# A change to a kernel

A Trainium2 kernel in raw Bass. Each change is traced through the code before it is run; then its result is given, and at the end why.

## The inputs

From the reference program:

~~~python
kernel_name = 'mk_adj_preln_d4_adj_r2_5a9217'
~~~

The reference program's inputs, by name, type and shape:

~~~text
x: float32 [2048, 128]
adj: float32 [2048, 2048]
L0_gnn_weight: float32 [128, 128]
L0_gnn_att_weight: float32 [4, 64]
L2_gnn_W: float32 [3, 128, 128]
L3_gnn_W: float32 [128, 128]
L3_gnn_a: float32 [1, 256]
~~~

## The kernel

This version passes the check below. Parts that the changes do not touch are left out, as marked.

~~~python
import math
import concourse.bass as bass
from concourse import mybir
from contextlib import ExitStack
F32 = mybir.dt.float32
F32R = mybir.dt.float32r
I32 = mybir.dt.int32
BF16 = mybir.dt.bfloat16
ALU = mybir.AluOpType
ACT = mybir.ActivationFunctionType
AX_X = mybir.AxisListType.X
P = 128
N = 2048
T = N // P
D = 128
# ... lines 16 to 26 left out
CHUNKS = ((0, 5), (5, 10), (10, 16))
NC = len(CHUNKS)
# ... lines 29 to 34 left out
def gnn_stack(nc, x, adj, w0, att0, w2, w3, a3, out):
    ctx = ExitStack()
    with ctx:
        def at(name, kb, shape, dt=F32):
            return nc.alloc_sbuf_tensor_at(name, shape, dt, offset=int((kb + LOW) * KB))
        def sem(name):
            return ctx.enter_context(nc.semaphore(name))
# ... lines 42 to 71 left out
        zc = [at(f"zc_{b}", B + 8 + 6 * b, [P, NC, H, P]) for b in range(4)]
        wc = [at(f"wc_{b}", B + 32 + 1.75 * b, [P, NC, WC]) for b in range(4)]
        ATc = [at(f"ATc_{b}", B + 39 + 0.75 * b, [P, NC, P], BF16) for b in range(2)]
# ... lines 75 to 110 left out
        Un = at("Un", 144, [P, T, D])
# ... lines 112 to 114 left out
        denc = [at(f"denc_{b}", 24 * b, [P, NC, N]) for b in range(2)]
# ... lines 116 to 125 left out
        um3 = at("um3", 203.375, [P, T])
        rp = at("rp", 203.5, [P, T, 2, 3], BF16)
        last3 = at("last3", 203.6875, [P, NC, 2])
        rest2 = at("rest2", 203.75, [P, T, 2])
        ATc3 = [at(f"ATc3_{b}", 196 + 1.5 * b, [P, NC, P]) for b in range(2)]
# ... lines 131 to 147 left out
        rc = [const(f"rc_{b}", [P, NC, 2]) for b in range(2)]
        mk = const("mk", [P, T])
        over3 = const("over3", [P, 1])
        dense3 = const("dense3", [P, 1], I32)
# ... lines 152 to 180 left out
        bank = [ctx.enter_context(nc.psum_tensor(f"bank{i}", [P, BANK], F32)) for i in range(8)]
# ... lines 182 to 205 left out
        pieces0_ready = sem("pieces0_ready")
        edge_bank = sem("edge_bank")
        some_ready = sem("some_ready")
        rank_bank = sem("rank_bank")
        iota_ready = sem("iota_ready")
        over_ready = sem("over_ready")
        over_bank = sem("over_bank")
        choice = sem("choice")
        g_ready = sem("g_ready")
        gathered = sem("gathered")
        w_copied = sem("w_copied")
        e_copied = sem("e_copied")
        exp0_ready = sem("exp0_ready")
        rows_ready = sem("rows_ready")
        rows_bank = sem("rows_bank")
        pc_ready = sem("pc_ready")
        pc_used = sem("pc_used")
        oc_copied = sem("oc_copied")
        rp_ready = sem("rp_ready")
        g3_ready = sem("g3_ready")
# ... lines 226 to 231 stand in the diff
        exp3_ready = sem("exp3_ready")
        qt_ready = sem("qt_ready")
        w3_ready = sem("w3_ready")
        ln_ready = sem("ln_ready")
        y_ready = sem("y_ready")
        t_ready = sem("t_ready")
        own3_ready = sem("own3_ready")
        yd_ready = sem("yd_ready")
        att3_ready = sem("att3_ready")
        att3_used = sem("att3_used")
        un3_kept = sem("un3_kept")
        ext_ready = sem("ext_ready")
        ext_bank = sem("ext_bank")
        guard_ready = sem("guard_ready")
        cur_ready = sem("cur_ready")
        uv_ready = sem("uv_ready")
        uv_free = sem("uv_free")
        p_ready = sem("p_ready")
        p_free = sem("p_free")
        oT_ready = sem("oT_ready")
# ... lines 252 to 260 left out
        acc_used = sem("acc_used")
        atr_ready = sem("atr_ready")
        xw_cur = sem("xw_cur")
        z_ready = sem("z_ready")
        den_ready = sem("den_ready")
        lo_ready = sem("lo_ready")
        num_bank = sem("num_bank")
        num_free = sem("num_free")
        dT_ready = sem("dT_ready")
        rec_ready = sem("rec_ready")
        att_ready = sem("att_ready")
        att_free = sem("att_free")
        u_bank = sem("u_bank")
        uT_ready = sem("uT_ready")
        u_turned = sem("u_turned")
        un_ready = sem("un_ready")
        pmax = sem("pmax")
        rec_seq = sem("rec_seq")
        act_seq = sem("act_seq")
        leaky_ready = sem("leaky_ready")
        dmax = sem("dmax")
        x_final = sem("x_final")
        passed = sem("passed")
# ... lines 284 to 290 stand in the diff
        def choose(engine, layer, by_slots, over_all):
            first = layer == 0
            engine.wait_ge(choice, 2 if first else 3)
            flag = engine.alloc_register(f"dense_{layer}_" + str(engine.engine).split(".")[-1])
            engine.reg_load(flag, (dense if first else dense3)[0:1, 0:1])
            with engine.If_ne(flag, 0):
                over_all()
            with engine.Else():
                by_slots()
        def sweep(engine, tile_step):
            for it in range(2):
                tile_step(it, it)
            with engine.Fori(1, HT - 1) as g:
                for b in range(2):
                    tile_step(2 * g + b, b)
            for it in range(T - 2, T):
                tile_step(it, it % 2)
        def within(it, ahead):
            return not isinstance(it, int) or 0 <= it + ahead < T
        def rounds(engine, lead, follow):
            lead(0, 0)
# ... lines 312 to 321 left out
        def steps(engine, lead, follow, turn=None):
# ... lines 323 to 338 left out
        def _(sp):
            sp.dma_start(X[:, :, :], x.rearrange("(t p) f -> p t f", p=P)).then_inc(x_loaded, 16)
            def load(it, b):
                sp.dma_start(a32[b][:, :], adj[bass.ds(it * P, P), :]).then_inc(a_loaded[b], 16)
# ... lines 343 to 355 left out
        def _(pool):
# ... lines 357 to 373 left out
            def diagonal(dst, col, n):
                if not isinstance(n, int) or n >= 2:
                    pool.wait_ge(bc_bank, n - 1)
                if not isinstance(n, int):
                    apart(pool)
                nc.gpsimd.tensor_tensor(dst[:, :].rearrange("p (t q) -> p t q", q=P),
                                        ident[:, :].unsqueeze(1).to_broadcast([P, 4, P]),
                                        col.unsqueeze(2).to_broadcast([P, 4, P]), ALU.mult).then_inc(diag_ready, 1)
# ... lines 382 to 387 left out
            for q in range(4):
                ts = slice(4 * q, 4 * q + 4)
                nc.gpsimd.tensor_tensor(rest0[:, :, 0:H * F1].rearrange("p t (h f) -> p t h f", f=F1), WH[:, ts, :, :],
                                        vcol[:, ts, :].unsqueeze(3).to_broadcast([P, 4, H, F1]),
                                        ALU.mult).then_inc(pieces0_ready, 1)
# ... lines 393 to 407 left out
            def over_all():
# ... lines 409 to 412 left out
                with pool.Fori(0, 2) as g:
                    for e in range(2):
                        h = 2 * g + e
                        pool.wait_ge(oT_ready, 4 * g + 2 * e + 2)
                        nc.gpsimd.tensor_copy(whc[e][:, :, :], WH[:, :, bass.ds(h, 1), :].rearrange("p t o f -> p t (o f)")).then_inc(cur_ready, 1)
                        nc.gpsimd.tensor_copy(cc[e][:, :], c1col[:, bass.ds(h, 1), :].rearrange("p o t -> p (o t)")).then_inc(cur_ready, 1)
                        nc.gpsimd.tensor_copy(cc2[e][:, :], c2col[:, bass.ds(h, 1), :].rearrange("p o t -> p (o t)")).then_inc(cur_ready, 1)
                        for half in range(2):
                            for k in range(4):
                                col = (pmcol, p2col)[k // 2]
                                t0 = HT * half + 4 * (k % 2)
                                diagonal(diag[k % 2], col[:, bass.ds(h, 1), t0:t0 + 4].rearrange("p o t -> p (o t)"),
                                         16 + 16 * g + 8 * e + 4 * half + k)
                pool.wait_ge(bc_bank, 48)
            def row_diagonals(it, b):
                pool.wait_ge(rows_bank, it + 1)
                if not isinstance(it, int):
                    apart(pool)
                nc.gpsimd.tensor_tensor(rows[b % 2][:, :, :], ident[:, :].unsqueeze(1).to_broadcast([P, H, P]),
                                        qcol[:, bass.ds(it, 1), :].rearrange("p o h -> p (o h)").unsqueeze(2)
                                        .to_broadcast([P, H, P]), ALU.mult).then_inc(rows_ready, 1)
# ... lines 434 to 464 left out
            def over_all3():
# ... lines 466 to 474 left out
                def z_step(jt, s=None):
                    for q in range(2):
                        if s is not None:
                            pool.wait_ge(lo_ready, 2 * s + q + 1)
                            if not isinstance(s, int):
                                apart(pool)
                        nc.gpsimd.tensor_tensor(zb[q][:, :, :],
                                                cB3[:, bass.ds(jt * P, P)].unsqueeze(1).to_broadcast([P, HT, P]),
                                                r3[:, HT * q:HT * q + HT].unsqueeze(2).to_broadcast([P, HT, P]),
                                                ALU.add).then_inc(z_ready, 1)
                def lo_step(s, jt, b):
# ... lines 486 to 490 left out
                    if isinstance(jt, int) and jt == T - 1:
# ... lines 492 to 495 left out
                def att_step(s, jt, b, half):
                    for c in range(2):
                        pool.wait_ge(rec_ready, 2 * s + c + 1)
                        nc.gpsimd.tensor_tensor(mx[c][:, :], dT[c][:, :], mx[c][:, :], ALU.mult).then_inc(att_ready, 1)
# ... lines 500 to 502 left out
            def times_own(it, b, c):
# ... lines 504 to 506 left out
                nc.gpsimd.tensor_tensor(own, own, yc[b][c][:, :], ALU.mult).then_inc(yd_ready, 1)
# ... lines 508 to 512 left out
            def by_slots3():
                sweep(pool, tile3)
                pool.wait_ge(num3_bank, 4 * (T - 1) + 8)
# ... lines 516 to 519 left out
        def _(act):
# ... lines 521 to 527 left out
            def turn_h(dst, use):
                for q in range(4):
                    act.wait_ge(hT_banks, 4 * use + q + 1)
                    nc.scalar.copy(dst[:, q * BANK:(q + 1) * BANK], bank[q][:, :]).then_inc(hT_ready, 1)
            def convert(g, b):
                act.wait_ge(a_loaded[b], 16 * g + 16)
                nc.scalar.copy(A[:, bass.ds(2 * g + b, 1), :].rearrange("p o n -> p (o n)"), a32[b][:, :]).then_inc(a_ready, 1)
# ... lines 535 to 541 left out
            nc.scalar.activation(qcol[:, :, :], qcol[:, :, :], ACT.Exp, scale=-0.8).then_inc(exp0_ready, 1)
            nc.scalar.activation(vcol[:, :, :], WX[:, :, H * F1:WC], ACT.Exp, scale=0.2).then_inc(exp0_ready, 1)
            act.wait_ge(exp0_ready, 2)
            nc.scalar.activation(WX[:, :, H * F1:WC], WX[:, :, H * F1:WC], ACT.Exp, scale=0.8).then_inc(exp0_ready, 1)
# ... lines 546 to 548 left out
            def over_all():
                for n in range(16):
                    act.wait_ge(bc_bank, n + 1)
                    nc.scalar.copy(cB[n // 4][:, (n % 4) * BANK:(n % 4 + 1) * BANK], bank[4 + n % 2][:, :]).then_inc(bc_copied, 1)
                with act.Fori(0, 2) as g:
                    for e in range(2):
                        for half in range(2):
                            u = 4 * g + 2 * e + half
                            for k in range(4):
# ... lines 558 to 560 left out
                                nc.scalar.copy((pmB, p2B)[k // 2][:, lo:lo + BANK], bank[4 + k % 2][:, :]).then_inc(bc_copied, 1)
# ... lines 562 to 570 left out
                            nc.scalar.copy(oT[half][:, 0:BANK], bank[2 * half][0:F1, :])
                            nc.scalar.copy(oT[half][:, BANK:HALF], bank[2 * half + 1][0:F1, :]).then_inc(oT_ready, 1)
            def slot_copies(it, b):
                act.wait_ge(gathered, it + 3)
                act.wait_ge(pc_used, it + 1)
                nc.scalar.copy(wc[b][:, :, :].rearrange("p c w -> p (c w)"), bank[b % 2][:, 0:NC * WC]).then_inc(w_copied, 1)
                act.wait_ge(pc_ready, it + 3)
                nc.scalar.copy(ATc[b % 2][:, :, :].rearrange("p c i -> p (c i)"),
                               bank[2 + b % 2][:, 0:NC * P]).then_inc(e_copied, 1)
            def copy_output(it):
                act.wait_ge(pc_used, it + 5)
                if not isinstance(it, int):
                    apart(act)
                nc.scalar.copy(Oc[:, bass.ds(it, 1), :, :].rearrange("p o h f -> p (o h f)"),
                               bank[7][:, 0:H * F1]).then_inc(oc_copied, 1)
            def previous_output(it, b):
                if not isinstance(it, int) or it > 0:
# ... lines 588 to 593 left out
            def products(dst, number, columns, turned=None, projected=None):
                for q in range(NG):
                    act.wait_ge(acc_used, NG * number + q + 1)
                    with act.Fori(0, GT // 2) as g:
                        for b in range(2):
                            act.wait_ge(mm_bank, T * number + GT * q + 2 * g + b + 1)
                            nc.scalar.copy(dst[q % 2][:, bass.ds(2 * g + b, 1), 0:columns].rearrange("p o n -> p (o n)"),
# ... lines 601 to 609 left out
            def odd_tile(t, done):
                act.wait_ge(mm_bank, done)
                nc.scalar.copy(Ar[t % 4][:, :, :], AT[:, :, t * P:t * P + P]).then_inc(ar_odd, 1)
            def wide_products(dst, number, turned=None, projected=None):
                for t in (1, 3):
                    odd_tile(t, T * number + (0 if number != 2 else t - 3))
                for q in range(NG):
                    act.wait_ge(acc_used, NG * number + q + 1)
                    for k in range(GT):
                        t = GT * q + k
                        act.wait_ge(mm_bank, T * number + t + 1)
                        nc.scalar.copy(dst[q % 2][:, k, 0:2 * D], bank[t % 2][:, 0:2 * D]).then_inc(mm_copied, 1)
# ... lines 622 to 631 left out
            def turned_group(dst, use):
                def run(q):
# ... lines 634 to 636 left out
                    nc.scalar.copy(dst[q % 2][:, :], bank[2 + q % 2][:, :]).then_inc(hT_ready, 1)
                return run
            def projected2(q):
                for t in range(GT * q, GT * q + GT):
                    act.wait_ge(proj_banks, 4 + t + 1)
                    nc.scalar.copy(ys[:, t, :], bank[4 + t % 4][:, 0:3 * D]).then_inc(proj_ready, 1)
            def projected3(q):
                act.wait_ge(proj_banks, 4 + T + 2 * q + 1)
                nc.scalar.copy(XW[:, GT * q:GT * q + 3, :].rearrange("p t f -> p (t f)"), bank[4][:, 0:3 * (D + 2)])
                nc.scalar.copy(XW[:, GT * q + 3, :], bank[7][:, 0:D + 2]).then_inc(proj_ready, 1)
                act.wait_ge(proj_ready, 4 + T + q + 1)
                ts = slice(GT * q, GT * q + GT)
                nc.scalar.activation(q3[:, ts].unsqueeze(2), XW[:, ts, D:D + 1], ACT.Exp, scale=0.99).then_inc(q3_ready, 1)
                act.wait_ge(proj_banks, 4 + T + 2 * q + 2)
                js = slice(q * BANK, q * BANK + BANK)
                nc.scalar.activation(qB3[:, js], bank[5][:, :], ACT.Exp, scale=0.99).then_inc(qt_ready, 1)
            for q in range(NG):
                act.wait_ge(shift_ready, q + 1)
                for t in range(GT * q, GT * q + GT):
                    last = nc.scalar.activation(h1[:, t, :], X[:, t, :], ACT.Relu, scale=rstd[:, t:t + 1],
# ... lines 657 to 662 left out
            for q in range(NG):
                act.wait_ge(bc_bank, 48 + q + 1)
                nc.scalar.copy(tB3[:, q * BANK:q * BANK + BANK], bank[6 - 4 * (q % 2)][:, :]).then_inc(bc_copied, 1)
            def broadcast_copies(n0):
                act.wait_ge(bc_copied, n0)
                for k in range(8):
                    act.wait_ge(bc_bank, n0 + k + 1)
                    nc.scalar.copy((cB3, rB3)[k // 4][:, (k % 4) * BANK:(k % 4 + 1) * BANK], bank[4 + k % 2][:, :]).then_inc(bc_copied, 1)
                act.wait_ge(bc_copied, n0 + 8)
            def over_all3():
                broadcast_copies(52)
                def den_step(s, jt, b):
                    act.wait_ge(num_bank, 2 * s + 2)
                    for q in range(2):
# ... lines 677 to 680 left out
                        nc.scalar.copy(den_hi[b][:, HT * q:HT * q + HT, :], z).then_inc(den_ready, 1)
                def dT_step(s, jt, b, half):
                    for c in range(2):
                        act.wait_ge(att_ready, 2 * s + c + 1)
                        apart(act)
                        lo = HALF * half + BANK * c
                        nc.scalar.activation(dT[c][:, :], rB3[:, lo:lo + BANK], ACT.Exp, bias=c3[:, bass.ds(jt, 1)])
                        nc.scalar.activation(dv[c][:, :], rB3[:, lo:lo + BANK], ACT.Exp, bias=c3s[:, bass.ds(jt, 1)],
                                             scale=0.01).then_inc(dT_ready, 1)
                    act.wait_ge(att_free, s + 1)
                    nc.scalar.copy(xwc[b][:, :], XW[:, bass.ds(jt, 1), 0:D].rearrange("p o f -> p (o f)")).then_inc(xw_cur, 1)
                steps(act, den_step, dT_step)
                for q in range(4):
                    act.wait_ge(u_bank, q + 1)
                    nc.scalar.copy(uT[:, q * BANK:(q + 1) * BANK], bank[4 + q][:, :]).then_inc(uT_ready, 1)
                for q in range(4):
                    act.wait_ge(u_turned, q + 1)
                    nc.scalar.copy(Un[:, 4 * q:4 * q + 4, :].rearrange("p t f -> p (t f)"), bank[q][:, :]).then_inc(un_ready, 1)
            def inverse(it, b, c):
                n = 4 * it + c
                act.wait_ge(num3_bank, n + 9)
                act.wait_ge(att3_used, n + 1)
# ... lines 703 to 713 stand in the diff
        @block.tensor
        def _(pe):
            def turn_h(src, layer, use):
                for t in range(T):
                    pe.wait_ge(h_ready, NG * layer + t // GT + 1)
                    last = nc.tensor.transpose(bank[t // 4][:, P * (t % 4):P * (t % 4) + P], src[:, t, :], ident[:, :])
                    if t % 4 == 3:
                        last.then_inc(hT_banks, 1)
            def broadcast(dg, n, b):
                pe.wait_ge(diag_ready, n + 1)
                if not isinstance(n, int) or n >= 2:
                    pe.wait_ge(bc_copied, n - 1)
                nc.tensor.matmul(bank[4 + b][:, :], ones[:, :], dg[b][:, :], start=True, stop=True).then_inc(bc_bank, 1)
            pe.wait_ge(const_ready, 7)
            turn_h(h0, 0, 0)
            pe.wait_ge(w_loaded, 80)
            for k in range(3):
                last = nc.tensor.transpose(bank[6][:, P * k:P * k + P], W2[:, k, :], ident[:, :])
            last.then_inc(w2T_banks, 1)
            pe.wait_ge(w2_ready, 1)
# ... lines 734 to 750 left out
            with pe.Fori(0, HT) as g:
                for b in range(2):
                    it = 2 * g + b
                    pe.wait_ge(a_ready, it + 1)
                    for grp in range(2):
                        pe.wait_ge(at_copied, 2 * it + grp + 1)
                        for k in range(8):
                            jt = 8 * grp + k
                            last = nc.tensor.transpose(
                                bankb[2 * b + grp][:, P * k:P * k + P],
                                A[:, bass.ds(it, 1), P * jt:P * jt + P].rearrange("p o n -> p (o n)"), identb[:, :])
                        last.then_inc(at_bank, 1)
                    pe.wait_ge(some_ready, it + 1)
                    for jt in range(T):
                        last = nc.tensor.matmul(bank[6 + b][:, jt:jt + 1],
                                                A[:, bass.ds(it, 1), P * jt:P * jt + P].rearrange("p o n -> p (o n)"),
# ... lines 767 to 775 left out
            for first, end in CHUNKS:
                for jt in range(first, end - 1):
                    nc.tensor.matmul(ranks[:, :, jt + 1:end], onesb[:, :],
                                     some[:, :, jt:jt + 1].to_broadcast([P, T, end - 1 - jt]), start=False, stop=False)
            nc.tensor.matmul(bank[4][:, 0:T * T], zeros[:, :], someF, start=False, stop=True).then_inc(rank_bank, 1)
            pe.wait_ge(over_ready, 1)
            nc.tensor.matmul(bank[5][:, 0:1], ones[:, :], over[:, :], start=True, stop=True).then_inc(over_bank, 1)
# ... lines 783 to 807 left out
            def gather(it, b):
# ... lines 809 to 811 left out
                for c, (first, end) in enumerate(CHUNKS):
                    for jt in range(first, end):
# ... lines 814 to 816 left out
                        last = nc.tensor.matmul(bank[2 + b % 2][:, P * c:P * c + P], G[b % 2][:, jt, :],
                                                AT[:, jt, bass.ds(it * P, P)], start=jt == first, stop=jt == end - 1)
# ... lines 819 to 824 left out
            def prepare(it, b):
                if not isinstance(it, int) or it < T - 1:
                    broadcast_rows(it + 1, (b + 1) % 4)
                    gather(it + 1, (b + 1) % 4)
            def slot_output(it, b):
                pe.wait_ge(pc_ready, it + 5)
                pe.wait_ge(w_copied, it + 3)
                if not isinstance(it, int) or it > 0:
                    pe.wait_ge(oc_copied, it)
                for h in range(H):
                    for c in range(NC):
                        last = nc.tensor.matmul(bank[7][:, F1 * h:F1 * h + F1], zc[b][:, c, h, :],
                                                wc[b][:, c, F1 * h:F1 * h + F1], start=c == 0, stop=c == NC - 1)
# ... lines 838 to 845 left out
            def product(adjacency, pieces, number, columns, turn=None, project=None):
                pe.wait_ge(pieces_ready, NG * number + NG)
                for q in range(NG):
                    with pe.Fori(0, GT // 2) as g:
                        for b in range(2):
                            pe.wait_ge(mm_copied, T * number + GT * q + 2 * g + b + 1)
                            for kt in range(T):
                                last = nc.tensor.matmul(bank[b][:, 0:columns],
                                                        adjacency[:, kt, bass.ds((GT * q + 2 * g + b) * P, P)],
# ... lines 855 to 916 left out
            nc.tensor.matmul(bank[7][:, 0:1], ones[:, :], over3[:, :], start=True, stop=True).then_inc(over_bank, 1)
# ... lines 918 to 925 left out
            def over_all3():
# ... lines 927 to 929 left out
                for c in range(4):
                    last = nc.tensor.matmul(bank[4 + c][:, :], zeros[:, :], zeros[:, 0:1].to_broadcast([P, BANK]),
                                            start=True, stop=False)
                def num_step(s, jt, b):
                    pe.wait_ge(lo_ready, 2 * s + 2)
                    pe.wait_ge(num_free, 2 * s + 2)
                    for kt in range(T):
                        if isinstance(s, int) and s % T == 0:
# ... lines 938 to 943 left out
                                if kt == T - 1 and part == 1:
                                    last.then_inc(num_bank, 1)
                def u_step(s, jt, b, half):
                    pe.wait_ge(xw_cur, s + 1)
                    for c in range(2):
                        pe.wait_ge(att_ready, 2 * s + c + 3)
                        last = nc.tensor.matmul(bank[4 + 2 * half + c][:, :], xwc[b][:, :], mx[c][:, :], start=False,
                                                stop=False)
                    last.then_inc(att_free, 1)
                steps(pe, num_step, u_step)
                for c in range(4):
                    nc.tensor.matmul(bank[4 + c][:, :], zeros[:, :], zeros[:, 0:1].to_broadcast([P, BANK]),
                                     start=False, stop=True).then_inc(u_bank, 1)
                pe.wait_ge(num_free, 4 * T + 4)
                for t in range(T):
                    pe.wait_ge(uT_ready, t // 4 + 1)
                    last = nc.tensor.transpose(bank[t // 4][:, P * (t % 4):P * (t % 4) + P], uT[:, P * t:P * t + P],
                                               ident[:, :])
                    if t % 4 == 3:
                        last.then_inc(u_turned, 1)
# ... lines 964 to 969 stand in the diff
                                         AT[:, jt, bass.ds(it * P, P)], start=jt == first, stop=jt == end - 1 and c > 0)
                    if c == 0:
                        nc.tensor.matmul(bank[4 + b][:, 0:P], Eb[:, bass.ds(it, 1), :].rearrange("p o s -> p (o s)"),
                                         identb[:, :], start=False, stop=True)
                    for jt in range(first, end):
                        last = nc.tensor.matmul(bank[4 + b][:, P * NC + 6 * c:P * NC + 6 * c + 6], G3[b][:, jt, :],
                                                rp[:, jt, :, :].rearrange("p w k -> p (w k)"),
                                                start=jt == first, stop=jt == end - 1)
# ... lines 978 to 983 stand in the diff
                    for part in range(NC):
                        last = nc.tensor.matmul(bank[c][:, P * k:P * k + P], denc[b][:, part, j0:j0 + P],
                                                ATc3[b][:, part, :], start=part == 0, stop=part == NC - 1)
                last.then_inc(num3_bank, 1)
            def u3(it, b, c):
                pe.wait_ge(att3_ready, 4 * it + c + 9)
                if c == 0:
                    pe.wait_ge(un3_kept, it + 1)
                for k in range(4):
                    last = nc.tensor.matmul(bank[6 + b][:, 0:D], yc[b][c][:, P * k:P * k + P], XW[:, 4 * c + k, 0:D],
                                            start=c == 0 and k == 0, stop=c == 3 and k == 3)
                last.then_inc(att3_used, 1)
            def tile3(it, b):
                for c in range(4):
                    num3(it, b, c)
                    if within(it, -1):
                        u3(it - 1, 1 - b, c)
                if within(it, 2):
                    gather3(it + 2, b)
            def by_slots3():
                pe.wait_ge(rp_ready, 10)
# ... lines 1005 to 1012 left out
        def _(dve):
# ... lines 1014 to 1039 left out
            def normal(layer, q, dst):
                dve.wait_ge(rstd_ready, NG * layer + q + 1)
                for t in range(GT * q, GT * q + GT):
                    last = nc.vector.tensor_scalar(dst[:, t, :], X[:, t, :], mv[:, t, 0:1], rstd[:, t:t + 1],
                                                   ALU.subtract, ALU.mult)
# ... lines 1045 to 1059 left out
            def join_wide(src, q, dst):
                then(nc.vector.tensor_tensor(dst[:, :, :], src[q % 2][:, :, D:2 * D], src[q % 2][:, :, 0:D], ALU.add))
                dve.sem_inc(acc_used, 1)
            def normal_group(layer, use, q, ring):
# ... lines 1064 to 1066 left out
                for k in range(GT):
                    t = GT * q + k
                    last = nc.vector.tensor_scalar(h[:, k, :], X[:, t, :], mv[:, t, 0:1], rstd[:, t:t + 1],
                                                   ALU.subtract, ALU.mult)
# ... lines 1071 to 1073 left out
            def join(src, number, q, dst):
# ... lines 1075 to 1077 left out
                dve.sem_inc(acc_used, 1)
# ... lines 1079 to 1087 left out
            for k in range(2):
                then(nc.vector.tensor_tensor(a3B[:, k, :], a3B[:, k, :], W3[:, 0:D], ALU.mult))
                then(nc.vector.tensor_reduce(W3[:, D + k:D + k + 1], a3B[:, k, :], AX_X, ALU.add))
            nc.vector.tensor_copy(a3B[:, :, :], W3[:, D:D + 2].unsqueeze(2).to_broadcast([P, 2, D])).then_inc(w3_ready, 1)
# ... lines 1092 to 1097 left out
            for k, col in enumerate((pcol, ccol)):
                then(nc.vector.tensor_tensor(pr, WH[:, :, :, 0:F],
                                             attB[:, :, F * k:F * k + F].unsqueeze(1).to_broadcast([P, T, H, F]), ALU.mult))
# ... lines 1101 to 1107 left out
            nc.vector.tensor_scalar(ext[:, H:2 * H], ext[:, H:2 * H], -1.0, None, ALU.mult).then_inc(ext_ready, 1)
            dve.wait_ge(ext_bank, 1)
            then(nc.vector.tensor_reduce(exm[:, :], bank[5][0:2 * H, 0:P], AX_X, ALU.max))
            nc.vector.tensor_scalar(exd[:, :], ident[0:2 * H, 0:2 * H], exm[:, 0:1], None, ALU.mult).then_inc(ext_ready, 1)
            dve.wait_ge(ext_bank, 2)
            then(nc.vector.tensor_copy(ctop[:, :], bank[5][:, 0:H]))
            then(nc.vector.tensor_scalar(cmin[:, :], bank[5][:, H:2 * H], -1.0, None, ALU.mult))
            then(nc.vector.tensor_tensor(spread[:, 0:H], ctop[:, :], cmin[:, :], ALU.subtract))
            then(nc.vector.tensor_reduce(spread[:, H:H + 1], spread[:, 0:H], AX_X, ALU.max))
            then(nc.vector.tensor_scalar(spread[:, H:H + 1], spread[:, H:H + 1], 60.0, None, ALU.is_gt))
            def leaky_sum(c):
                then(nc.vector.tensor_tensor(cmax[:, :, :], pcol[:, :, :], c, ALU.add))
                then(nc.vector.tensor_scalar(tcol[:, :, :], cmax[:, :, :], 0.2, None, ALU.mult))
                then(nc.vector.tensor_tensor(mcol[:, :, :], cmax[:, :, :], tcol[:, :, :], ALU.max))
            Cs = ctop[:, :].unsqueeze(1).to_broadcast([P, T, H])
# ... lines 1123 to 1126 left out
            for it in range(T):
# ... lines 1128 to 1133 left out
                nc.vector.tensor_scalar(some[:, it, :], bank[6 + it % 2][:, 0:T], 0.0, None,
                                        ALU.is_gt).then_inc(some_ready, 1)
# ... lines 1136 to 1139 left out
            then(nc.vector.tensor_tensor(slots[:, :, :], bank[4][:, 0:T * T].rearrange("p (i j) -> p i j", j=T),
                                         some[:, :, :], ALU.mult))
            then(nc.vector.tensor_reduce(over[:, :], slots[:, :, :].rearrange("p i j -> p (i j)"), AX_X, ALU.max))
            then(nc.vector.tensor_scalar(over[:, :], over[:, :], float(P - 1), None, ALU.is_gt))
            then(nc.vector.tensor_tensor(over[:, :], over[:, :], spread[:, H:H + 1], ALU.max))
            dve.sem_inc(over_ready, 1)
            nc.vector.tensor_copy(slotb[:, :, :], slots[:, :, :]).then_inc(choice, 1)
            dve.wait_ge(over_bank, 1)
            nc.vector.tensor_scalar(dense[:, :], bank[5][:, 0:1], 0.0, None, ALU.is_gt).then_inc(choice, 1)
            def finish(o):
# ... lines 1150 to 1153 left out
                then(nc.vector.tensor_tensor(Os[:, :, :, :], tcol[:, :, :].unsqueeze(3).to_broadcast([P, T, H, F1]),
                                             wsum[:, :, :].unsqueeze(1).to_broadcast([P, T, H, F1]), ALU.mult))
                then(nc.vector.tensor_tensor(Ow, Ow, Osw, ALU.add))
                then(nc.vector.reciprocal(tcol[:, :, :].unsqueeze(3), o[:, :, :, F:F1]))
                then(nc.vector.tensor_tensor(o[:, :, :, 0:F], o[:, :, :, 0:F],
                                             tcol[:, :, :].unsqueeze(3).to_broadcast([P, T, H, F]), ALU.mult))
                X4 = X[:, :, :].rearrange("p t (h f) -> p t h f", h=H)
                then(nc.vector.tensor_tensor(X4, X4, o[:, :, :, 0:F], ALU.add))
            def over_all():
# ... lines 1163 to 1167 left out
                for it in range(T):
                    for h in range(H):
                        then(nc.vector.tensor_tensor_reduce(out=junk[:, :], in0=A[:, it, :], in1=cB[h][:, :], scale=1.0,
                                                            scalar=0.0, op0=ALU.mult, op1=ALU.max,
                                                            accum_out=cmax[:, it, h:h + 1]))
                then(nc.vector.tensor_tensor(cmax[:, :, :], cmax[:, :, :],
                                             cmin[:, :].unsqueeze(1).to_broadcast([P, T, H]), ALU.add))
                leaky_sum(cmax[:, :, :])
                dve.wait_ge(pieces0_ready, 25)
                nc.vector.tensor_scalar(p2col[:, :, :].rearrange("p h t -> p t h"), pcol[:, :, :], 0.2, None,
                                        ALU.mult).then_inc(guard_ready, 1)
                nc.vector.tensor_tensor(pmcol[:, :, :].rearrange("p h t -> p t h"), pcol[:, :, :], mcol[:, :, :],
                                        ALU.subtract).then_inc(guard_ready, 1)
                nc.vector.tensor_scalar(c2col[:, :, :], c1col[:, :, :], 0.2, None, ALU.mult).then_inc(guard_ready, 1)
# ... lines 1182 to 1186 left out
                with dve.Fori(0, 2) as g:
                    for e in range(2):
                        for half in range(2):
# ... lines 1190 to 1202 left out
                            nc.vector.tensor_copy(O[:, HT * half:HT * half + HT, bass.ds(2 * g + e, 1), :].rearrange("p t o f -> p t (o f)"),
# ... lines 1204 to 1207 left out
            def one_hot(it, b):
                dve.wait_ge(gathered, it + 1)
                if not isinstance(it, int):
                    apart(dve)
                nc.vector.tensor_tensor(G[b % 2][:, :, :], iota[:, :].unsqueeze(1).to_broadcast([P, T, P]),
                                        slotb[:, bass.ds(it, 1), :].rearrange("p o j -> p (o j)").unsqueeze(2)
                                        .to_broadcast([P, T, P]), ALU.is_equal).then_inc(g_ready, 1)
            def next_one_hot(it, b):
                if not isinstance(it, int) or it < T - 1:
                    one_hot(it + 1, (b + 1) % 4)
            def slot_weights(it, b):
# ... lines 1219 to 1222 left out
                for c in range(NC):
                    for h in range(H):
                        last = nc.vector.scalar_tensor_tensor(
                            zc[b][:, c, h, :], bank[4 + 2 * (b % 2)][:, P * h:P * h + P],
                            wc[b][:, c, H * F1 + h:H * F1 + h + 1], ATc[b % 2][:, c, :], ALU.max, ALU.mult)
# ... lines 1228 to 1237 left out
            for q in range(NG):
                dve.wait_ge(rstd_ready, NG + q + 1)
                nc.vector.scalar_tensor_tensor(var[:, group(q)].unsqueeze(2), mv[:, group(q), 0:1], -1.0,
                                               rstd[:, group(q)].unsqueeze(2), ALU.mult, ALU.mult).then_inc(shift_ready, 1)
# ... lines 1242 to 1245 left out
            def layer1(q):
# ... lines 1247 to 1253 left out
                then(nc.vector.tensor_tensor(inv[:, gq], inv[:, gq], deg[:, gq], ALU.mult))
                join(accs, 0, q, sg)
                then(nc.vector.tensor_tensor(sg[:, :, :], sg[:, :, :], inv[:, gq].unsqueeze(2).to_broadcast([P, GT, D]),
                                             ALU.mult))
# ... lines 1258 to 1269 left out
            for q in range(NG):
                dve.wait_ge(mm_copied, T + GT * q + GT + 2)
                join_wide(accs, q, sg)
                then(nc.vector.scalar_tensor_tensor(sg[:, :, :], sg[:, :, :], 2.0, ys[:, group(q), D:2 * D], ALU.mult,
# ... lines 1274 to 1282 left out
            def one_hot3(it, b):
                dve.wait_ge(g3_used, it + 1)
                if not isinstance(it, int):
                    apart(dve)
                nc.vector.tensor_tensor(G3[b][:, :, :], iota[:, :].unsqueeze(1).to_broadcast([P, T, P]),
                                        slotb[:, bass.ds(it, 1), :].rearrange("p o j -> p (o j)").unsqueeze(2)
                                        .to_broadcast([P, T, P]), ALU.is_equal).then_inc(g3_ready, 1)
            one_hot3(0, 0)
            one_hot3(1, 1)
            nc.vector.memset(Eb[:, :, :], 0.0).then_inc(rp_ready, 1)
            nc.vector.tensor_copy(last3[:, :, 0:1], zeros[:, 0:NC].unsqueeze(2)).then_inc(rp_ready, 1)
            nc.vector.tensor_copy(last3[:, :, 1:2], ident[:, P - 1:P].to_broadcast([P, NC]).unsqueeze(2)).then_inc(rp_ready, 1)
            dve.wait_ge(rp_ready, 3)
            nc.vector.tensor_scalar(Eb[:, :, P - 1:P], mk[:, :].unsqueeze(2), 1.0, None, ALU.add).then_inc(rp_ready, 1)
            def exponentials(q):
# ... lines 1298 to 1300 left out
                for k, f in enumerate((1.0, 0.01, -0.99)):
                    last = nc.vector.tensor_scalar(x3[:, ts, k:k + 1], XW[:, ts, D + 1:D + 2], f * part, None, ALU.mult)
                then(last)
                then(nc.vector.tensor_scalar(e3[:, ts, :], x3[:, ts, :], 1.0 / math.factorial(TAYLOR), None, ALU.mult))
                for n in range(TAYLOR - 1, 0, -1):
                    then(nc.vector.scalar_tensor_tensor(e3[:, ts, :], e3[:, ts, :], 1.0 / math.factorial(n), x3[:, ts, :],
                                                        ALU.add, ALU.mult))
                then(nc.vector.tensor_scalar(e3[:, ts, :], e3[:, ts, :], 1.0, None, ALU.add))
                for _ in range(HALVINGS):
                    then(nc.vector.tensor_tensor(e3[:, ts, :], e3[:, ts, :], e3[:, ts, :], ALU.mult))
                dve.sem_inc(exp3_ready, 1)
            layer2(0)
            layer2(1)
            exponentials(0)
            layer2(2)
            exponentials(1)
            layer2(3)
            exponentials(2)
            dve.wait_ge(proj_ready, 4 + T + NG)
            then(nc.vector.tensor_tensor(cr2[:, :, :], CR, CR, ALU.mult))
            then(nc.vector.tensor_reduce(over3[:, :], cr2[:, :, :].rearrange("p t k -> p (t k)"), AX_X, ALU.max))
            nc.vector.tensor_scalar(over3[:, :], over3[:, :], 100.0, over[:, 0:1], ALU.is_gt, ALU.max).then_inc(over_ready, 1)
            for col, k in ((c3, 0), (r3, 1)):
# ... lines 1324 to 1329 stand in the diff
            nc.vector.tensor_tensor(rest2[:, :, :], ul3[:, :, :], rp[:, :, :, 0], ALU.subtract).then_inc(rp_ready, 1)
            dve.wait_ge(rp_ready, 7)
            nc.vector.tensor_copy(rp[:, :, :, 1], rest2[:, :, :]).then_inc(rp_ready, 1)
            dve.wait_ge(rp_ready, 8)
# ... lines 1334 to 1341 stand in the diff
                        nc.vector.tensor_copy(ATr[:, kt, :], AT[:, kt, HALF * half:HALF * half + HALF]).then_inc(atr_ready, 1)
                narrow(0, range(T))
                def leaky_step(s, jt, b):
                    for q in range(2):
                        dve.wait_ge(z_ready, 2 * s + q + 1)
                        nc.vector.scalar_tensor_tensor(zb[q][:, :, :], zb[q][:, :, :], 0.01, zb[q][:, :, :], ALU.mult,
                                                       ALU.max).then_inc(leaky_ready, 1)
                def rec_step(s, jt, b, half):
                    dve.wait_ge(att_free, s + 2)
                    for c in range(2):
                        dve.wait_ge(num_bank, 2 * s + c + 5)
                        nc.vector.tensor_scalar(mx[c][:, :], bank[2 * b + c][:, :], TINY, None, ALU.max).then_inc(rec_seq, 1)
                        dve.wait_ge(dT_ready, 2 * s + c + 1)
                        nc.vector.tensor_tensor(dT[c][:, :], dT[c][:, :], dv[c][:, :], ALU.max).then_inc(dmax, 1)
                        dve.wait_ge(dmax, 2 * s + c + 1)
                        nc.vector.scalar_tensor_tensor(dT[c][:, :], bank[2 * b + c][:, :], 0.0, dT[c][:, :],
                                                       ALU.not_equal, ALU.mult).then_inc(num_free, 1)
                        dve.wait_ge(rec_seq, 2 * s + c + 1)
                        dve.wait_ge(num_free, 2 * s + c + 5)
                        nc.vector.reciprocal(mx[c][:, :], mx[c][:, :]).then_inc(rec_ready, 1)
                def second_half():
                    dve.wait_ge(num_bank, 2 * T + 4)
                    narrow(1, range(T))
                steps(dve, leaky_step, rec_step, second_half)
                dve.wait_ge(un_ready, 4)
                for q in range(NG - 1):
# ... lines 1368 to 1375 stand in the diff
                    dve.wait_ge(denc_ready, 3 * it - 3)
                nc.vector.tensor_tensor(ul, last3[:, :, :].unsqueeze(3), pieces[:, :, :, 2:3], ALU.add).then_inc(rc_seq, 1)
                dve.wait_ge(rc_seq, 3 * it + 1)
                nc.vector.tensor_tensor(ul, ul, pieces[:, :, :, 1:2], ALU.add).then_inc(rc_seq, 1)
                dve.wait_ge(rc_seq, 3 * it + 2)
                nc.vector.tensor_tensor(ul, ul, pieces[:, :, :, 0:1], ALU.add).then_inc(rc_seq, 1)
                dve.wait_ge(rc_seq, 3 * it + 3)
                dve.sem_inc(e3_copied, 1)
            def den3(it, b, c):
                dve.wait_ge(rc_seq, 3 * it + 3)
                dve.wait_ge(num3_bank, 4 * it + 4)
                nc.vector.tensor_scalar(denc[b][:, c, :], qB3[:, :], rc[b][:, c, 0:1], rc[b][:, c, 1:2],
                                        ALU.mult, ALU.max).then_inc(denc_ready, 1)
            def own3(it, b):
                if within(it, -2):
                    dve.wait_ge(att3_ready, 4 * it + 4)
                if not isinstance(it, int):
                    apart(dve)
                nc.vector.tensor_tensor(dTc[b][:, :, :],
                                        tB3[:, bass.ds(it * P, P)].unsqueeze(1).to_broadcast([P, T, P]),
                                        q3[:, :].unsqueeze(2).to_broadcast([P, T, P]), ALU.max).then_inc(own3_ready, 1)
            def times_y(it, b, c):
                n = 4 * it + c
                dve.wait_ge(y_ready, n + 1)
                dve.wait_ge(att3_ready, n + 7)
                nc.vector.tensor_tensor(tc[c % 2][:, :], bank[c][:, :], yc[b][c][:, :], ALU.mult).then_inc(t_ready, 1)
            def refine(it, b, c):
                n = 4 * it + c
                dve.wait_ge(yd_ready, n + 1)
                dve.wait_ge(t_ready, n + 5)
# ... lines 1406 to 1417 stand in the diff
                for c in range(4):
                    if within(it, 1):
                        if c < NC:
                            den3(it + 1, 1 - b, c)
                        else:
                            own3(it + 1, 1 - b)
                    times_y(it, b, c)
                    if c > 0:
                        refine(it, b, c - 1)
                    if c == 2 and within(it, 2):
                        edges3(it + 2, b)
                    if not within(it, 1) and c < NG - 1:
                        if c == 0:
# ... lines 1431 to 1438 stand in the diff
                dve.wait_ge(q3_ready, NG)
                dve.wait_ge(qt_ready, NG)
                for c in range(NC):
                    den3(0, 0, c)
                dve.wait_ge(bc_copied, 52)
# ... lines 1444 to 1450 stand in the diff
            for q in range(NG):
                dve.wait_ge(mm_copied, 3 * T + GT * q + GT + 2)
                join_wide(accs3, q, s3)
                nc.vector.tensor_tensor(X[:, group(q), :], X[:, group(q), :], s3[:, :, :], ALU.add).then_inc(x_final, 1)
                dve.wait_ge(x_final, q + 1)
_INS = ["x", "adj", "L0_gnn_weight", "L0_gnn_att_weight", "L2_gnn_W", "L3_gnn_W", "L3_gnn_a"]
def kernel(**inputs):
    import numpy as np
    import concourse.bacc as bacc
    from concourse import mybir as mb
    from concourse.bass_utils import run_bass_kernel_spmd
    nc = bacc.Bacc("TRN2", target_bir_lowering=False, num_devices=1, dynamic_dma_scratch_size=1024)
    arrays, args = {}, []
    for name in _INS:
        a = np.ascontiguousarray(inputs[name])
        arrays[f"in_{name}"] = a
        args.append(nc.dram_tensor(f"in_{name}", a.shape, mb.dt.from_np(a.dtype), kind="ExternalInput").ap())
    args.append(nc.dram_tensor("out_0", (N, D), mb.dt.float32, kind="ExternalOutput").ap())
    gnn_stack(nc, *args)
    r = run_bass_kernel_spmd(nc, [arrays], core_ids=[0])
    return r.results[0]["out_0"]
~~~

## The check

Each version is built for the chip and then run in the instruction-level simulator with its race detector on. The run must end, and the outputs must be finite and agree with the reference within bounds. A version can fail by a data race, a semaphore race, a deadlock, NaN or inf, wrong values, a read of memory that it has not written, or a refusal by the build. The simulator fills memory that was never written with NaN and refuses most reads of bytes that still belong to an earlier tile.

## Change 1, to the kernel above

~~~diff
--- before.py
+++ after.py
@@ -226,6 +226,7 @@
         g3_used = sem("g3_used")
         rc_seq = sem("rc_seq")
         e3_copied = sem("e3_copied")
+        at3_ready = sem("at3_ready")
         denc_ready = sem("denc_ready")
         num3_bank = sem("num3_bank")
         q3_ready = sem("q3_ready")
@@ -284,7 +285,7 @@
         stored = sem("stored")
         CREDIT = {uv_free: 2, p_free: 2, oT_ready: 4, o_turned: 2, o_kept: 2, at_copied: 4, mm_copied: 2,
                   some_ready: 2, gathered: 2, w_copied: 2, e_copied: 2, rows_bank: 2, pc_ready: 4,
-                  g3_used: 2, e3_copied: 2, num3_bank: 8, acc_used: 2, t_ready: 4, att3_ready: 8, att3_used: 8, un3_kept: 2,
+                  g3_used: 2, e3_copied: 2, at3_ready: 2, num3_bank: 8, acc_used: 2, t_ready: 4, att3_ready: 8, att3_used: 8, un3_kept: 2,
                   pc_used: 4, num_bank: 4, num_free: 4, att_ready: 2, att_free: 2}
         def apart(engine):
             engine.sem_inc(passed, 1)
@@ -703,11 +704,29 @@
                 nc.scalar.activation(yc[b][c][:, :], bank[c][:, :], ACT.Ln).then_inc(ln_ready, 1)
                 act.wait_ge(ln_ready, n + 1)
                 nc.scalar.activation(yc[b][c][:, :], yc[b][c][:, :], ACT.Exp, scale=-1.0).then_inc(y_ready, 1)
+            def edges3(it, b):
+                act.wait_ge(g3_used, it + 3)
+                act.wait_ge(num3_bank, 4 * it + 4)
+                nc.scalar.copy(ATc3[b][:, :, :].rearrange("p c i -> p (c i)"), bank[4 + b][:, 0:NC * P]).then_inc(at3_ready, 1)
+            def keep3(it, b):
+                act.wait_ge(att3_used, 4 * it + 12)
+                if not isinstance(it, int):
+                    apart(act)
+                nc.scalar.activation(Un[:, bass.ds(it, 1), :].rearrange("p o f -> p (o f)"), bank[6 + b][:, 0:D], ACT.Copy,
+                                     scale=um3[:, bass.ds(it, 1)]).then_inc(un3_kept, 1)
             def tile3(it, b):
                 for c in range(4):
                     inverse(it, b, c)
+                if within(it, -1):
+                    keep3(it - 1, 1 - b)
+                if within(it, 2):
+                    edges3(it + 2, b)
             def by_slots3():
+                act.wait_ge(rp_ready, 10)
+                edges3(0, 0)
+                edges3(1, 1)
                 sweep(act, tile3)
+                keep3(T - 1, 1)
                 act.wait_ge(num3_bank, 4 * (T - 1) + 8)
             choose(act, 3, by_slots3, over_all3)
             wide_products(accs3, 3)
@@ -964,6 +983,7 @@
             def gather3(it, b):
                 pe.wait_ge(g3_ready, it + 1)
                 pe.wait_ge(e3_copied, it + 1)
+                pe.wait_ge(at3_ready, it + 1)
                 for c, (first, end) in enumerate(CHUNKS):
                     for jt in range(first, end):
                         nc.tensor.matmul(bank[4 + b][:, P * c:P * c + P], G3[b][:, jt, :],
@@ -978,6 +998,7 @@
                 last.then_inc(g3_used, 1)
             def num3(it, b, c):
                 pe.wait_ge(denc_ready, 3 * it + 3)
+                pe.wait_ge(at3_ready, it + 3)
                 pe.wait_ge(t_ready, 4 * it + c + 1)
                 for k in range(4):
                     j0 = P * (4 * c + k)
@@ -1324,6 +1345,8 @@
                 nc.vector.tensor_copy(col[:, :].unsqueeze(2), CR[:, :, k:k + 1])
             nc.vector.tensor_scalar(c3s[:, :].unsqueeze(2), CR[:, :, 0:1], 0.01, None, ALU.mult).then_inc(logits_ready, 1)
             exponentials(3)
+            dve.wait_ge(over_bank, 2)
+            nc.vector.tensor_scalar(dense3[:, :], bank[7][:, 0:1], 0.0, None, ALU.is_gt).then_inc(choice, 1)
             nc.vector.tensor_tensor(um3[:, :].unsqueeze(2), ul3[:, :, 0:1], mk[:, :].unsqueeze(2), ALU.mult).then_inc(rp_ready, 1)
             nc.vector.tensor_copy(rp[:, :, :, 0], ul3[:, :, :]).then_inc(rp_ready, 1)
             dve.wait_ge(rp_ready, 6)
@@ -1334,8 +1357,6 @@
             nc.vector.tensor_tensor(rest2[:, :, :], rest2[:, :, :], rp[:, :, :, 1], ALU.subtract).then_inc(rp_ready, 1)
             dve.wait_ge(rp_ready, 9)
             nc.vector.tensor_copy(rp[:, :, :, 2], rest2[:, :, :]).then_inc(rp_ready, 1)
-            dve.wait_ge(over_bank, 2)
-            nc.vector.tensor_scalar(dense3[:, :], bank[7][:, 0:1], 0.0, None, ALU.is_gt).then_inc(choice, 1)
             def over_all3():
                 def narrow(half, tiles):
                     for kt in tiles:
@@ -1368,8 +1389,7 @@
                     split_wide(Un[:, group(q), :], pcs3, q)
             def edges3(it, b):
                 dve.wait_ge(g3_used, it + 3)
-                dve.wait_ge(num3_bank, 4 * it + 4)
-                nc.vector.tensor_copy(ATc3[b][:, :, :].rearrange("p c i -> p (c i)"), bank[4 + b][:, 0:NC * P])
+                dve.wait_ge(at3_ready, it + 3)
                 pieces = bank[4 + b][:, NC * P:NC * P + 6 * NC].rearrange("p (c w k) -> p c w k", w=2, k=3)
                 ul = rc[b][:, :, :].unsqueeze(3)
                 if within(it, -2):
@@ -1406,12 +1426,6 @@
                 nc.vector.scalar_tensor_tensor(yc[b][c][:, :], tc[c % 2][:, :], 2.0,
                                                dTc[b][:, 4 * c:4 * c + 4, :].rearrange("p j i -> p (j i)"),
                                                ALU.subtract, ALU.mult).then_inc(att3_ready, 1)
-            def keep3(it, b):
-                dve.wait_ge(att3_used, 4 * it + 12)
-                if not isinstance(it, int):
-                    apart(dve)
-                nc.vector.tensor_tensor(Un[:, bass.ds(it, 1), :].rearrange("p o f -> p (o f)"), bank[6 + b][:, 0:D],
-                                        um3[:, bass.ds(it, 1)].to_broadcast([P, D]), ALU.mult).then_inc(un3_kept, 1)
             def tile3(it, b):
                 if within(it, 2):
                     one_hot3(it + 2, b)
@@ -1431,8 +1445,6 @@
                             dve.wait_ge(un3_kept, GT * (NG - 1) + 2)
                         split_wide(Un[:, group(c), :], pcs3, c)
                 refine(it, b, 3)
-                if within(it, -1):
-                    keep3(it - 1, 1 - b)
             def by_slots3():
                 dve.wait_ge(rp_ready, 10)
                 edges3(0, 0)
@@ -1444,7 +1456,6 @@
                 own3(0, 0)
                 edges3(1, 1)
                 sweep(dve, tile3)
-                keep3(T - 1, 1)
                 dve.wait_ge(un3_kept, T + 2)
             choose(dve, 3, *counted(by_slots3, over_all3))
             split_wide(Un[:, group(NG - 1), :], pcs3, NG - 1)
~~~

### Trace

1. The hunks, in order.
 - A new semaphore `at3_ready`, and `at3_ready: 2` in `CREDIT`.
 - ACT gains `edges3` (PSUM `bank[4 + b]` columns 0..383 into `ATc3[b]`) and `keep3` (`bank[6 + b]` times `um3` into `Un`), with calls in `tile3` and `by_slots3` and a wait on `rp_ready` 10.
 - PE: `gather3` waits `at3_ready` it+1, and `num3` waits `at3_ready` it+3.
 - DVE: the `dense3` write moves ahead of `um3` and the `rp` pieces. `edges3` loses its copy and its `num3_bank` wait and gains `at3_ready` it+3. `keep3` and its calls go.

2. Credits. With 2 starting credits, a wait `at3_ready >= it + 3` means it+1 ACT copies, so the copy of tile `it` is done. `gather3(it)` waits it+1, which is it-1 copies: tile it-2, the previous user of `bank[4 + b]`. For tiles 0 and 1 the credits satisfy it. Only ACT's `edges3` increments the semaphore in the printed code. The lines that hand out the credits are left out; the new name stands in the same dictionary. Counts agree.

3. Does ACT overwrite `ATc3[b]` while PE reads it? `edges3(it)` waits `num3_bank, 4 * it + 4`; less the credit of 8 that is 4(it-2)+4 increments, so all four `num3` of tile it-2 are done. For it = 0 and 1 the waits are 4 and 8, met by credit. At a middle trip, it = 7 in `tile3` calls `edges3(9, 1)`: 40 - 8 = 32, tiles 0..7 finished. Closed by that wait.

4. Does ACT read the gather before it lands? `act.wait_ge(g3_used, it + 3)` less 2 is it+1, meaning `gather3(it)` is done. The increment sits on its last matmul, and the Trainium skill's tensor-engine page states that matmuls complete in program order. All three chunks write their 128 columns, so 0..383 are all written.

5. Bank conflict on `bank[4 + b]`. ACT reads columns 0..383 and DVE reads 384..401 of the same bank; the PSUM page warns that even two readers of one bank and quadrant collide. DVE `edges3(it)` now has `dve.wait_ge(at3_ready, it + 3)`, so it reads after ACT is finished. PE rewrites the bank in `gather3(it+2)`, which waits `e3_copied` it+3 (less 2: DVE done with tile it) and `at3_ready` it+3 (ACT done with it). All three are ordered.

6. `num3` reading `ATc3[b]`: the new `pe.wait_ge(at3_ready, it + 3)` closes the read after write. DVE's removed `num3_bank` wait protected the `ATc3` overwrite. Does anything else in DVE `edges3` need it? `den3` keeps its own `num3_bank` wait before it overwrites `denc[b]`. Closed.

7. `keep3` on ACT. `att3_used, 4 * it + 12` less 8 is 4it+4, so `u3(it, 3)` is done. For tile 0 it is called in ACT's `tile3(1)`, wait 12, four `u3` groups; for tile 15, after the sweep, wait 72, all 64. PE's `u3(it, 0)` waits `un3_kept` it+1, less 2 is it-1: `keep3(it-2)`, the previous user of `bank[6 + b]`. ACT does not read the bank while PE writes it.

8. Readers of `Un`. In tile 15 DVE waits `un3_kept` at `GT * (NG - 1) + 2` = 14, so 12 tiles are kept, covering groups 0..2. After the sweep it waits T+2 = 18, which is 16 tiles. These once ordered DVE against itself; they now order DVE behind ACT, and the numbers hold.

9. `um3` is written by DVE and read by ACT. `rp_ready` counts: memset 1, `last3` 2 and 3, `Eb` 4, `um3` 5, then 6 to 10. ACT's new `act.wait_ge(rp_ready, 10)` needs all ten increments, so it follows the `um3` write.

10. Is the new instruction legal? ACT reads PSUM fp32 and writes SBUF fp32. Scale is `um3[:, ds(it, 1)]`, a [P, 1] operand, which the ScalarE page allows beside a per-function table; Copy sits in every set as filler. The value is `in * um3` as before. The dynamic destination slice has `apart(act)` before it, as in `copy_output`.

11. Deadlock? Consider the ring within tile it.
 - DVE at c = 2 waits for ACT's `edges3(it+2)`.
 - ACT reaches it after `inverse(it, 3)` and `keep3(it-1)`.
 - `inverse(it, 3)` needs `num3(it, 3)`, and `att3_used` 4it+4 less 8, `u3(it-2)`.
 - `num3(it, 3)` needs `t_ready` 4it+4 less 4 = 4it: `times_y(it-1, 3)`, in DVE's previous tile.
 - `keep3(it-1)` needs `u3(it-1, 3)`, needing `refine(it-1, 3)`, the end of DVE's previous tile.
 - `gather3(it+2)` needs `one_hot3(it+2)` at the start of DVE's tile it, `e3_copied` for tile it and `at3_ready` for tile it.

 None needs DVE beyond c = 2 of tile it. In the other direction, `num3(it+1)` sits behind `gather3(it+2)` on PE anyway, so ACT's wait adds no inversion.

12. First and last trips. ACT does `edges3(0, 0)` and `edges3(1, 1)`, waiting for gathers 0 and 1. DVE calls `edges3(0, 0)`, `den3`, `own3`, `edges3(1, 1)`, needing of `at3_ready` only those copies. PE's own prologue (lines 1005 to 1012) is left out beyond its `rp_ready` wait; the gathers need only `one_hot3` 0 and 1, issued earlier, and credits. `sweep` runs 0, 1, 2..13, 14, 15; in the loop it+2 is at most 15, and at 14 and 15 `within(it, 2)` is false. Sixteen copies in all. No cycle.

13. The moved `dense3`. It waits `over_bank` 2, whose matmul needs the second `over_ready`, issued by DVE before `exponentials(3)`. PE's lines 855 to 916 before that matmul are left out; no printed wait on `rp_ready` precedes the branch. With `choice` at 3 earlier, engines may enter while DVE still makes `um3`, `rest2` and `rp`. On the slots side ACT, PE and DVE all wait `rp_ready` 10, and Pool's `times_own` waits are further on. `bank[7]` is rewritten only after `choice`, and the `dense3` read precedes that increment. On the dense side, whether a buffer overlays `ul3` or `rest2` is in left-out lines; nothing printed shows it.

14. Overlays of `ATc3` (196 to 199) and `Un` (144 to 152), now first written by ACT. `edges3(0)` follows `rp_ready` 10 on DVE and `gather3(0)` on PE, so it is behind the earlier work of both; `keep3` comes later still. After the branch, `wide_products` on ACT begins behind `keep3(15)`, later than before.

15. Weighing. No fault follows from the printed lines; the remaining doubt is the earlier `choice` against unseen overlays on the dense side. The riskiest new access is ACT reading `bank[4 + b]` beside DVE's read of it, closed by `dve.wait_ge(at3_ready, it + 3)`. The forecast is a pass.

Verdict before the run: it passes the check (chance of passing: 84 in 100).

### Result

The version passed the check.

## Why change 1 passed

A near version failed with a data race:

~~~text
PsumBankConflict: PSUM bank conflict (core 0): Activation READ(bank4) and the earlier DVE READ(bank4) both use PSUM bank 4, partitions 0-31, and nothing orders them: the earlier instruction is DVE instruction #689 and engine Activation is only synchronized with DVE instructions through #688.
Prior Instruction I-10877 : DVE TensorTensor wait:S[g3_used]>=3 out=[dt.float32@rc_0_189_set:[[6, 128], [1, 6]]] in=[dt.float32@last3_176_set:[[6, 128], [1, 6]], dt.float32@bank4_set+386:[[512, 128], [3, 6]]] op=AluOpType.add  update:S[rc_seq]++1
[cut]
~~~

From that version to this one:

~~~diff
--- before.py
+++ after.py
@@ -1390,4 +1390,5 @@
             def edges3(it, b):
                 dve.wait_ge(g3_used, it + 3)
+                dve.wait_ge(at3_ready, it + 3)
                 pieces = bank[4 + b][:, NC * P:NC * P + 6 * NC].rearrange("p (c w k) -> p c w k", w=2, k=3)
                 ul = rc[b][:, :, :].unsqueeze(3)
~~~

The place most likely to break is one PSUM bank with two readers. After `gather3(it, b)`, ACT copies columns 0 to 383 of `bank[4 + b]` into `ATc3[b]`, while DVE adds from columns 384 to 401 of the same bank. Before the change DVE did both reads, so they were on one engine.

The rule comes from the PSUM page of the Trainium skill: two engines on the same bank and quadrant collide, read against read included, whatever the columns. The message applies the same rule.

The near version lacked `dve.wait_ge(at3_ready, it + 3)`. Its DVE read waited only `S[g3_used]>=3`, the `it = 0` value, so the finished gather released DVE and ACT together. The message names the DVE add from `bank4_set+386` and an Activation read of bank 4. ACT was synchronized with DVE only through #688, and the read is #689.

With the wait, less the credit of 2, DVE needs it+1 ACT copies. The next gather into that bank waits both `e3_copied` and `at3_ready` for the earlier tile, and the next ACT copy waits `g3_used`. Reads and rewrite are therefore ordered in turn.

On a chip. No chip run of this version is shown, and a pass in the simulator leaves that open.

The trace in hindsight. The forecast was right. Step 5 decided it: it names the two reads of `bank[4 + b]` and closes them with the same wait that the near version lacks. The recounts hold: `at3_ready` it+3 less 2 is it+1 copies, `num3_bank` 40 less 8 is 32, `att3_used` 72 less 8 is 64, `un3_kept` 14 and 18 mean 12 and 16 tiles, and `rp_ready` reaches 10.



Steps 12, 13 and 14 rested partly on left-out lines: PE's prologue, the dense-side overlays and earlier users of the addresses. The pass settles that the checker found no race there on the branch it ran. The DVE add in the near version's message stands in `edges3`, which only `by_slots3` calls, so that run took the slots branch; nothing shows the dense branch run.

To carry over. When one of two reads of a PSUM bank moves to another engine, check that a semaphore orders the two readers with each other, and not only each with the matmul that filled the bank, even where their columns are disjoint.
